# A change to a kernel

A Trainium2 kernel in raw Bass. Each change is traced through the code before it is run; then its result is given, and at the end why.

## The inputs

From the reference program:

~~~python
kernel_name = 'mk_decoder_postln_d2_seqx_r8_528cd2'
~~~

The reference program's inputs, by name, type and shape:

~~~text
x: float32 [16, 64, 128]
ctx_1024: float32 [16, 64, 128]
L0_attn_qkv_w: float32 [128, 384]
L0_attn_qkv_b: float32 [384]
L0_attn_out_w: float32 [128, 128]
L0_attn_out_b: float32 [128]
L0_attn_g_attn: float32 [128]
L0_attn_b_attn: float32 [128]
L0_attn_g1: float32 [128]
L0_attn_b1: float32 [128]
L0_attn_g2: float32 [128]
L0_attn_b2: float32 [128]
L0_attn_w_ctx: float32 [128, 128]
L0_attn_w_x: float32 [128, 128]
L0_attn_b_inl: float32 [128]
L0_attn_ff_w1: float32 [128, 512]
L0_attn_ff_b1: float32 [512]
L0_attn_ff_w2: float32 [512, 128]
L0_attn_ff_b2: float32 [128]
L0_xattn_Wq: float32 [128, 128]
L0_xattn_Wkv: float32 [128, 16]
L0_xattn_Wo: float32 [128, 128]
L0_ffn_w1: float32 [512, 128]
L0_ffn_conv_w: float32 [512, 1, 3]
L0_ffn_conv_b: float32 [512]
L0_ffn_w2: float32 [128, 512]
L1_attn_w_qkv: float32 [16, 3, 128, 64]
L1_attn_w_o: float32 [1024, 128]
L1_xattn_w_q: float32 [128, 128]
L1_xattn_w_k: float32 [128, 128]
L1_xattn_w_v: float32 [128, 128]
L1_xattn_w_o: float32 [128, 128]
L1_ffn_wq: float32 [128, 128]
L1_ffn_wk: float32 [128, 128]
L1_ffn_wv: float32 [128, 128]
L1_ffn_wo: float32 [128, 128]
L1_ffn_w_router: float32 [128, 8]
L1_ffn_wg: float32 [8, 128, 384]
L1_ffn_wu: float32 [8, 128, 384]
L1_ffn_wd: float32 [8, 384, 128]
L1_ffn_g1: float32 [128]
L1_ffn_g2: float32 [128]
~~~

## The kernel

This version passes the check below. Parts that the changes do not touch are left out, as marked.

~~~python
from contextlib import ExitStack, contextmanager
import numpy as np
import concourse.bass as bass
from concourse import mybir
F32 = mybir.dt.float32
BF16 = mybir.dt.bfloat16
F32R = mybir.dt.float32r
U32 = mybir.dt.uint32
ALU = mybir.AluOpType
ACT = mybir.ActivationFunctionType
AX = mybir.AxisListType.X
P = 128
B, S, D = 16, 64, 128
NTOK = B * S
NT = NTOK // P
HALF = NTOK // 2
TH = NT // 2
H, HD = 16, 8
FF = 512
NC = FF // P
NP1, N1 = 8, 64
NE, HID = 8, 384
HC = HID // P
NPAR = 14 + 2 * NC
ROUND = 1.5 * 2.0**23
MASKED = -1e30
# ... lines 27 to 50 stand in the diff
    def line(v):
        return v.rearrange("(a n) -> a n", a=1)
    def row(v):
        return v.rearrange("(a n) -> a n", a=1).to_broadcast([P, v.shape[0]])
    prow = ch["prow"]
    first = [
        (ch["X"][:, :, :], ins["x"].rearrange("(t b) s d -> (b s) t d", b=2)),
        (ch["identf"][:, :], cst["identf"]),
        (ch["wqkv0"][:, :], ins["L0_attn_qkv_w"]),
        (ch["causalf"][:, :], cst["causal"]), (ch["head_of"][:, :], cst["head_of"]),
        (ch["rows"][:, 0, :], row(ins["L0_attn_qkv_b"][2 * D:3 * D])),
    ]
    for n, name in enumerate(["L0_attn_g_attn", "L0_attn_b_attn", "L0_attn_g1", "L0_attn_b1", "L0_attn_g2",
                              "L0_attn_b2", "L0_attn_b_inl", "L0_attn_out_b", "L1_ffn_g1", "L1_ffn_g2"]):
        first.append((prow[n:n + 1, :], line(ins[name])))
    first.append((prow[10:14, :].rearrange("n (b d) -> n b d", b=2),
                  ins["L0_attn_qkv_b"][0:2 * D].rearrange("(n a d) -> n a d", a=1, d=64).to_broadcast([4, 2, 64])))
    first.append((prow[14:14 + NC, :], ins["L0_attn_ff_b1"].rearrange("(c p) -> c p", p=P)))
    first.append((prow[14 + NC:NPAR, :], ins["L0_ffn_conv_b"].rearrange("(c p) -> c p", p=P)))
    later = [
        (ch["wo0"][:, :], ins["L0_attn_out_w"]),
        (ch["rows"][:, 1, :], row(ins["L0_attn_out_b"])),
# ... lines 73 to 75 left out
        (ch["rows"][:, 2, :], row(ins["L0_attn_ff_b2"])),
        (ch["C"][:, :, :], ins["ctx_1024"].rearrange("(t b) s d -> (b s) t d", b=2)),
        (ch["xwq"][:, :], ins["L0_xattn_Wq"]), (ch["xwkv"][:, :], ins["L0_xattn_Wkv"]),
        (ch["xwo"][:, :], ins["L0_xattn_Wo"]),
# ... lines 80 to 86 left out
        (ch["mwq"][:, :], ins["L1_ffn_wq"]), (ch["mwk"][:, :], ins["L1_ffn_wk"]),
        (ch["mwv"][:, :], ins["L1_ffn_wv"]), (ch["mwo"][:, :], ins["L1_ffn_wo"]),
        (ch["wrout"][:, :], ins["L1_ffn_w_router"]),
    ]
    for e in range(2):
        for n, name in enumerate(("L1_ffn_wg", "L1_ffn_wu")):
            later.append((ch["We"][:, e, n * HID:(n + 1) * HID], ins[name][e]))
        later.append((ch["Wd"][:, e, :, :], ins["L1_ffn_wd"][e].rearrange("(c p) d -> p c d", p=P)))
    with ExitStack() as st:
        loaded, small_done, ones_set, turned, kept = stage_semaphores(
            nc, ch, "loaded", "small_done", "ones_set", "turned", "kept")
        psum = ch["psum"]
        block = st.enter_context(stage_block(nc, ch))
        all_loaded = 16 * len(first)
        @block.sync
        def _(sp):
            for dst, src in first[0::2]:
                sp.dma_start(dst, src).then_inc(loaded, 16)
        @block.gpsimd
        def _(pool):
            pool.memset(ch["minus_half"][:, :], -0.5).then_inc(small_done, 1)
# ... lines 108 to 110 left out
            pool.tensor_copy(ch["identb"][:, :], ch["identf"][:, :]).then_inc(small_done, 1)
# ... lines 112 to 114 left out
        def _(act):
            for dst, src in first[1::2]:
                act.dma_start(dst, src).then_inc(loaded, 16)
            act.wait_ge(turned, 1)
            act.activation(ch["params"][:, :], psum[:, 6, 0:NPAR], ACT.Copy).then_inc(kept, 1)
            act.wait_ge(kept, 1)
        @block.vector
        def _(dve):
            dve.memset(ch["ones"][:, :], 1.0).then_inc(ones_set, 1)
            dve.wait_ge(ones_set, 1)
        @block.tensor
        def _(pe):
# ... lines 127 to 166 stand in the diff
                for half in range(2):
# ... lines 168 to 174 stand in the diff
                for half in range(2):
                    act.wait_ge(turned, half + 1)
# ... lines 177 to 184 stand in the diff
                rows = out.rearrange("(t b) s d -> (b s) t d", b=2)
                for half in range(2):
                    sp.wait_ge(normed, TH * (half + 1))
# ... lines 188 to 194 stand in the diff
        return src[:, :].rearrange("p (t b s) -> p b t s", b=2, s=S)[:, b]
    with ExitStack() as st:
# ... lines 197 to 208 stand in the diff
                    mm.then_inc(done, 1)
        @block.tensor
        def _(pe):
            four(pe, (wq, wk), qk_done)
            for half in range(2):
                for i in range(TH):
                    mm = pe.matmul(psum[:, 4 + half, i * P:(i + 1) * P], srckv[:, tile_cols(half * TH + i)], wv,
                                   start=True, stop=True)
                mm.then_inc(v_done, 1)
            if rotated is not None:
# ... lines 219 to 226 stand in the diff
                for n in range(4):
                    act.wait_ge(rot_done, n + 1)
                    act.activation(ch["rot"][:, n, :], psum[:, n, :], ACT.Copy).then_inc(rot_kept, 1)
                act.wait_ge(rot_kept, 4)
            act.wait_ge(qk_kept, 4)
        @block.vector
        def _(dve):
            for half in range(2):
                dve.wait_ge(v_done, half + 1)
                v = ch["V"][:, half * TH:(half + 1) * TH, :]
                p = psum[:, 4 + half, :].rearrange("p (t d) -> p t d", d=D)
                if bias:
                    dve.tensor_tensor(v, p, ch["rows"][:, 0, :].unsqueeze(1).to_broadcast([P, TH, D]), ALU.add)\
# ... lines 240 to 242 left out
            if rotated is not None:
                for n in range(4):
# ... lines 245 to 247 left out
                    dve.tensor_tensor(x, x, ch["cos"][:, :].unsqueeze(1).to_broadcast([P, NT, S]), ALU.mult)\
# ... lines 249 to 251 left out
                    dve.tensor_tensor(x, x, r, ALU.add).then_inc(mixed, 1)
                dve.wait_ge(mixed, 8)
            dve.wait_ge(v_kept, 2)
        if rotated is not None:
            @block.gpsimd
            def _(pool):
                for n in range(4):
                    r = ch["rot"][:, n, :].rearrange("p (t s) -> p t s", s=S)
                    pool.wait_ge(rot_kept, n + 1)
                    pool.tensor_tensor(r, r, ch["sin"][:, :].unsqueeze(1).to_broadcast([P, NT, S]), ALU.mult)\
                        .then_inc(mixed_k, 1)
def small_attention(nc, ch, causal=False, zero_keys=0, loads=()):
    psum = ch["psum"]
    scale = float(HD) ** -0.5
    Qd, Kx, Vd, Pr, Pn, PT, mx, den, rden = (ch[n] for n in ("Qd", "Kx", "Vd", "Pr", "Pn", "PT", "mx", "den", "rden"))
    pad, AT = ch["pad"], ch["AT"]
    with ExitStack() as st:
        (keys_spread, query_placed, scores_done, max_done, pad_max, centred, exp_done, pad_done, sum_done, sum_pad,
         inverse_done, probs_done, turned, turned_kept, values_placed, pv_done, out_kept, arrived) = stage_semaphores(
            nc, ch, "keys_spread", "query_placed", "scores_done", "max_done", "pad_max", "centred", "exp_done",
            "pad_done", "sum_done", "sum_pad", "inverse_done", "probs_done", "turned", "turned_kept",
            "values_placed", "pv_done", "out_kept", "arrived")
        block = st.enter_context(stage_block(nc, ch))
        def rounds(eng, before, step):
            before()
            step(0, 0)
            with eng.Fori(0, NT // 2 - 2) as i:
# ... lines 279 to 284 left out
        if loads:
            @block.sync
            def _(sp):
                for dst, src in loads:
                    sp.dma_start(dst, src).then_inc(arrived, 16)
                sp.wait_ge(arrived, 16 * len(loads))
        @block.gpsimd
        def _(pool):
            def spread_keys(t, s):
                pool.wait_ge(scores_done, t + 1)
                k = ch["KP"][:, :, tile_cols(t, S)]
                pool.tensor_tensor(Kx[:, s, :, :, :], k.unsqueeze(2).to_broadcast([P, 2, 8, S]),
                                   ch["head_of"][:, :].unsqueeze(1).unsqueeze(3).to_broadcast([P, 2, 8, S]),
                                   ALU.mult).then_inc(keys_spread, 1)
            def normalise(t, s):
                pool.wait_ge(inverse_done, t + 1)
                pool.wait_ge(turned, t + 1)
# ... lines 302 to 315 left out
        def _(act):
            def place_query(t, s):
                act.wait_ge(scores_done, t + 1)
                for b in range(2):
                    rows = slice(64 * b, 64 * b + 64)
                    act.activation(Qd[rows, s, :, 64 * b:64 * b + 64], ch["QP"][rows, :, tile_cols(t, S)], ACT.Copy)\
                        .then_inc(query_placed, 1)
            def place_values(t, s):
                act.wait_ge(pv_done, t + 1)
                for b in range(2):
                    for odd in range(2):
                        src = ch["V"][64 * b:64 * b + 64, bass.ds(t, 1), :].rearrange(
                            "p a (g m o d) -> p (a g) m o d", g=4, m=2, o=2)[:, :, :, odd, :]
                        dst = Vd[64 * odd:64 * odd + 64, s, b, :, :].rearrange("p g (a d) -> p g a d", d=HD)
                        act.activation(dst[:, :, odd:odd + 7:6, :], src, ACT.Copy).then_inc(values_placed, 1)
            def exponentials(t, s):
                act.wait_ge(centred, t + 3)
                act.activation(Pr[:, s, :, :], Pr[:, s, :, :], ACT.Exp, scale=scale).then_inc(exp_done, 1)
                if zero_keys:
                    act.activation(pad[:, s, :], mx[:, s, :], ACT.Exp, scale=-scale).then_inc(pad_done, 1)
            def keep_turned(t, s):
                act.wait_ge(turned, t + 3)
# ... lines 338 to 366 left out
        def _(dve):
# ... lines 368 to 375 left out
            def centre(t, s):
                dve.wait_ge(pad_max if zero_keys else max_done, t + 1)
                dve.wait_ge(probs_done, t + 1)
                dve.tensor_tensor(Pr[:, s, :, :], scores_of(s), mx[:, s, :].unsqueeze(2).to_broadcast([P, H, S]),
                                  ALU.subtract).then_inc(centred, 1)
            def invert(t, s):
                dve.wait_ge(exp_done, t + 1)
                dve.tensor_reduce(den[:, s, :], Pr[:, s, :, :], AX, ALU.add).then_inc(sum_done, 1)
                dve.wait_ge(sum_done, t + 1)
                if zero_keys:
                    dve.wait_ge(pad_done, t + 1)
                    dve.scalar_tensor_tensor(out=den[:, s, :], in0=pad[:, s, :], scalar=float(zero_keys),
                                             in1=den[:, s, :], op0=ALU.mult, op1=ALU.add).then_inc(sum_pad, 1)
# ... lines 389 to 402 left out
        def _(pe):
# ... lines 404 to 415 left out
            def turn(t, s):
# ... lines 417 to 421 left out
                mm.then_inc(turned, 1)
# ... lines 423 to 432 left out
            def before():
                pe.sem_inc(scores_done, 2)
                pe.sem_inc(pv_done, 2)
                pe.sem_inc(turned, 2)
# ... lines 437 to 446 left out
def project_add(nc, ch, wo, dst, adds, featT=None, feat_bias=None):
    psum, AT = ch["psum"], ch["AT"]
    with ExitStack() as st:
        proj_done, added, feat_done, feat_kept = stage_semaphores(nc, ch, "proj_done", "added", "feat_done",
                                                                  "feat_kept")
        block = st.enter_context(stage_block(nc, ch))
        @block.tensor
        def _(pe):
            for half in range(2):
                for i in range(TH):
                    mm = pe.matmul(psum[:, half, i * P:(i + 1) * P], AT[:, tile_cols(half * TH + i)], wo,
                                   start=True, stop=True)
                mm.then_inc(proj_done, 1)
            if featT is not None:
                for half in range(2):
                    pe.matmul(psum[:, 2 + half, :], wo, AT[:, half * HALF:(half + 1) * HALF], start=True, stop=True)\
                        .then_inc(feat_done, 1)
        @block.vector
        def _(dve):
            n = 0
            for half in range(2):
                dve.wait_ge(proj_done, half + 1)
                cols = slice(half * TH, (half + 1) * TH)
                cur = psum[:, half, :].rearrange("p (t d) -> p t d", d=D)
                for a in adds:
                    if n and cur is not None and n % len(adds):
                        dve.wait_ge(added, n)
                    term = a[:, cols, :] if len(a.shape) == 3 else a.unsqueeze(1).to_broadcast([P, TH, D])
                    dve.tensor_tensor(dst[:, cols, :], cur, term, ALU.add).then_inc(added, 1)
                    cur = dst[:, cols, :]
                    n += 1
            dve.wait_ge(added, n)
        if featT is not None:
            @block.scalar
            def _(act):
                for half in range(2):
                    act.wait_ge(feat_done, half + 1)
# ... lines 484 to 489 stand in the diff
        w, u, drift, slowed, pulled = (st.enter_context(nc.sbuf_tensor(n, [P, 2, HALF], F32))
                                       for n in ("w", "u", "drift", "slowed", "pulled"))
        pre_done, tanh_done, speed_done, state_done, parts_done, drift_done = (
            stage_semaphores(nc, ch, f"{n}0", f"{n}1") for n in
            ("pre_done", "tanh_done", "speed_done", "state_done", "parts_done", "drift_done"))
        (cleared,) = stage_semaphores(nc, ch, "cleared")
        block = st.enter_context(stage_block(nc, ch))
        def half_of(a, h):
            return a[:, h * HALF:(h + 1) * HALF]
        @block.tensor
        def _(pe):
# ... lines 501 to 508 left out
        def _(act):
            def parts(h, i):
                act.wait_ge(state_done[h], i + 1)
                act.wait_ge(drift_done[h], i + 1)
                act.activation(slowed[:, h, :], w[:, h, :], ACT.Copy, scale=1.0 - dt).then_inc(parts_done[h], 1)
                act.activation(pulled[:, h, :], half_of(xs, h), ACT.Copy, scale=dt * dt).then_inc(parts_done[h], 1)
            def squash(h, i):
                act.wait_ge(pre_done[h], i + 1)
                act.wait_ge(speed_done[h], i + 1)
                act.activation(u[:, h, :], psum[:, h, :], ACT.Tanh, bias=ch["params"][:, 6:7])\
# ... lines 519 to 522 left out
            parts(0, 0)
            with act.Fori(0, steps) as i:
                squash(0, i)
                parts(1, i)
                squash(1, i)
                parts(0, i + 1)
        @block.gpsimd
        def _(pool):
            def drifts(h, i):
                pool.wait_ge(parts_done[h], 2 * i + 2)
                pool.wait_ge(speed_done[h], i + 1)
                pool.tensor_tensor(drift[:, h, :], slowed[:, h, :], pulled[:, h, :], ALU.subtract)\
# ... lines 535 to 543 left out
        def _(dve):
# ... lines 545 to 547 left out
            with dve.Fori(0, steps) as i:
                for h in range(2):
                    dve.wait_ge(tanh_done[h], i + 2)
                    dve.wait_ge(drift_done[h], i + 2)
                    dve.scalar_tensor_tensor(out=w[:, h, :], in0=u[:, h, :], scalar=dt * dt, in1=drift[:, h, :],
                                             op0=ALU.mult, op1=ALU.add).then_inc(speed_done[h], 1)
                    dve.wait_ge(speed_done[h], i + 2)
                    dve.tensor_tensor(half_of(xs, h), half_of(xs, h), w[:, h, :], ALU.add)\
                        .then_inc(state_done[h], 1)
def turn_add(nc, ch, featT, dst, add):
    psum = ch["psum"]
    with ExitStack() as st:
        turned, added = stage_semaphores(nc, ch, "turned", "added")
        block = st.enter_context(stage_block(nc, ch))
        @block.tensor
        def _(pe):
            for half in range(2):
                for i in range(TH):
                    mm = pe.transpose(psum[:, half, i * P:(i + 1) * P], featT[:, tile_cols(half * TH + i)],
                                      ch["identf"][:, :])
                mm.then_inc(turned, 1)
        @block.vector
        def _(dve):
            for half in range(2):
                dve.wait_ge(turned, half + 1)
                cols = slice(half * TH, (half + 1) * TH)
# ... lines 574 to 579 stand in the diff
        hidden = st.enter_context(nc.sbuf_tensor("hidden", [P, NC, NTOK], F32))
        up_done, gelu_done, down_done, rest_done, added = stage_semaphores(
            nc, ch, "up_done", "gelu_done", "down_done", "rest_done", "added")
        absum_done, total_done, scaled, ternary, ctx_turned, ctx_kept, yw_turned, ternary_turned, ready, prepared, w_high = \
            stage_semaphores(nc, ch, "absum_done", "total_done", "scaled", "ternary", "ctx_turned", "ctx_kept",
                             "yw_turned", "ternary_turned", "ready", "prepared", "w_high")
        block = st.enter_context(stage_block(nc, ch))
        @block.tensor
        def _(pe):
            def up(half):
                for c in range(NC):
                    if half:
                        pe.wait_ge(gelu_done, c + 1)
                    pe.matmul(psum[:, c, :], ch["ffw1"][:, c * P:(c + 1) * P], XT[:, half * HALF:(half + 1) * HALF],
                              start=True, stop=True).then_inc(up_done, 1)
            def down(half):
                pe.wait_ge(gelu_done, NC * (half + 1))
                for i in range(TH):
                    for c in range(NC):
                        mm = pe.matmul(psum[:, 4 + half, i * P:(i + 1) * P], hidden[:, c, tile_cols(half * TH + i)],
# ... lines 600 to 602 left out
            for half in range(2):
                for i in range(TH):
                    mm = pe.transpose(psum[:, 6 + half, i * P:(i + 1) * P], ch["C"][:, half * TH + i, :],
                                      ch["identf"][:, :])
# ... lines 607 to 611 left out
            for i in range(4):
                mm = pe.transpose(psum[:, 6, i * P:(i + 1) * P], ch["ywo"][:, i, :], ch["identf"][:, :])
# ... lines 614 to 617 left out
            for m in range(2):
                for c in range(NC):
                    at = m * FF // 2 + c * 64
                    mm = pe.transpose(psum[:, 7, at:at + 64].bitcast(BF16), ch["wtern"][:, m, c * P:(c + 1) * P],
# ... lines 622 to 626 left out
        def _(act):
            def gelu(half):
                for c in range(NC):
                    act.wait_ge(up_done, half * NC + c + 1)
                    act.activation(hidden[:, c, half * HALF:(half + 1) * HALF], psum[:, c, :], ACT.Gelu,
                                   bias=ch["params"][:, 14 + c:15 + c]).then_inc(gelu_done, 1)
            gelu(0)
            for half in range(2):
                act.wait_ge(ctx_turned, half + 1)
                act.activation(ch["CT"][:, half * HALF:(half + 1) * HALF], psum[:, 6 + half, :], ACT.Copy)\
# ... lines 637 to 639 left out
            act.activation(ch["yw"][:, :], psum[:, 6, :], ACT.Copy).then_inc(ready, 1)
# ... lines 641 to 645 left out
        def _(dve):
# ... lines 647 to 650 left out
            dve.tensor_tensor(dst[:, :, :], x0[:, :, :], x2[:, :, :], ALU.add).then_inc(rest_done, 1)
            dve.wait_ge(rest_done, 1)
            dve.tensor_tensor(dst[:, :, :], dst[:, :, :], ch["rows"][:, 2, :].unsqueeze(1).to_broadcast([P, NT, D]),
                              ALU.add).then_inc(rest_done, 1)
# ... lines 655 to 660 left out
            for m, w in enumerate((w1, w2)):
                dve.tensor_scalar(w, w, ch["winv"][:, m:m + 1], ROUND, ALU.mult, ALU.add).then_inc(scaled, 1)
                dve.wait_ge(scaled, 3 + 2 * m)
                dve.tensor_scalar(w, w, -ROUND, 1.0, ALU.add, ALU.min).then_inc(scaled, 1)
# ... lines 665 to 667 left out
            for half in range(2):
                dve.wait_ge(down_done, half + 1)
                cols = slice(half * TH, (half + 1) * TH)
                dve.tensor_tensor(dst[:, cols, :], psum[:, 4 + half, :].rearrange("p (t d) -> p t d", d=D),
                                  dst[:, cols, :], ALU.add).then_inc(added, 1)
            dve.wait_ge(added, 2)
        @block.gpsimd
        def _(pool):
            for m in range(2):
                pool.tensor_copy(ch["xwkr"][:, m, :].rearrange("p (h d) -> p h d", d=HD),
                                 ch["xwkv"][:, m * HD:(m + 1) * HD].unsqueeze(1).to_broadcast([P, H, HD]))\
                    .then_inc(prepared, 1)
            for m, w in enumerate(("mwq", "mwk")):
                src = ch[w][:, :].rearrange("p (h r d) -> p h r d", r=2, d=HD // 2)
                turned = ch["mrot"][:, m, :].rearrange("p (h r d) -> p h r d", r=2, d=HD // 2)
                pool.tensor_scalar(turned[:, :, 0, :], src[:, :, 1, :], -1.0, None, ALU.mult).then_inc(prepared, 1)
                pool.tensor_copy(turned[:, :, 1, :], src[:, :, 0, :]).then_inc(prepared, 1)
# ... lines 685 to 690 left out
def quantize(dve, chain, at, dst, src, tmp, scale, clipped=True):
    dve.tensor_scalar(tmp, src, scale, ROUND, ALU.mult, ALU.add).then_inc(chain, 1)
    dve.wait_ge(chain, at + 1)
    dve.tensor_scalar(tmp, tmp, ROUND + 127.0, ROUND - 128.0, ALU.min, ALU.max).then_inc(chain, 1)
    dve.wait_ge(chain, at + 2)
    return dve.tensor_scalar(dst, tmp, -ROUND, None, ALU.add)
def quantized_ffn(nc, ch, x, dst):
    psum, identf, identb = ch["psum"], ch["identf"], ch["identb"]
    wT = ch["wternT"]
    w1T, w2T = wT[:, 0, :], wT[:, 1, :].rearrange("p (c d) -> p c d", d=D)
    with ExitStack() as st:
        def sb(n, shape, dt=F32):
            return st.enter_context(nc.sbuf_tensor(n, [P, *shape], dt))
# ... lines 704 to 709 left out
        (chain, x_quantized, x_turned, x_kept, rows_done, rows_kept, hid_done, grid_done, centre_done, conv_done,
         silu_done, h_turned, h_quantized, hq_turned, hq_kept, down_done, added) = stage_semaphores(
# ... lines 712 to 714 left out
        block = st.enter_context(stage_block(nc, ch))
# ... lines 716 to 718 left out
        def add_tile(dve, t):
            dve.wait_ge(down_done, t + 1)
            dve.scalar_tensor_tensor(out=dst[:, t, :], in0=psum[:, 6 + t % 2, 0:D], scalar=back[:, 1, t:t + 1],
                                     in1=x[:, t, :], op0=ALU.mult, op1=ALU.add).then_inc(added, 1)
        @block.vector
        def _(dve):
# ... lines 725 to 740 left out
            for u in range(UNITS):
# ... lines 742 to 746 left out
                cols = slice(half * HALF, (half + 1) * HALF)
# ... lines 748 to 753 left out
                dve.scalar_tensor_tensor(out=y[:, :, 1:S], in0=g[:, :, 0:S - 1], scalar=ch["convw"][:, c, 0:1],
                                         in1=y[:, :, 1:S], op0=ALU.mult, op1=ALU.add).then_inc(conv_done, 1)
                dve.wait_ge(conv_done, 2 * u + 1)
                dve.scalar_tensor_tensor(out=y[:, :, 0:S - 1], in0=g[:, :, 1:S], scalar=ch["convw"][:, c, 2:3],
                                         in1=y[:, :, 0:S - 1], op0=ALU.mult, op1=ALU.add).then_inc(conv_done, 1)
# ... lines 759 to 773 left out
            dve.wait_ge(added, NT)
        @block.scalar
        def _(act):
# ... lines 777 to 787 left out
            for u in range(UNITS):
                c, half = divmod(u, 2)
                act.wait_ge(grid_done, u + 1)
                act.activation(mix[:, c, half * HALF:(half + 1) * HALF], grid[:, u % 2, 0:HALF], ACT.Identity,
                               scale=ch["convw"][:, c, 1:2], bias=ch["params"][:, 14 + NC + c:15 + NC + c]).then_inc(centre_done, 1)
# ... lines 793 to 802 left out
        def _(pe):
# ... lines 804 to 820 left out
            def turn_hidden(t):
                pe.wait_ge(silu_done, UNITS - 1 if t < TH else UNITS)
# ... lines 823 to 828 left out
            for t in range(NT):
# ... lines 830 to 840 left out
                if t >= 2:
                    pe.wait_ge(added, t - 1)
# ... lines 843 to 846 left out
def wide_attention(nc, ch, w_qkv, w_o, dst):
    psum, XT = ch["psum"], ch["XT"]
    Pr, PT, mx, den, rden = (ch[n] for n in ("Pr", "PT", "mx", "den", "rden"))
    with ExitStack() as st:
        def sb(n, shape):
            return st.enter_context(nc.sbuf_tensor(n, [P, *shape], F32))
        W, Wo = sb("W", [2, 3, 2, N1]), sb("Wo", [2, D])
        QK, Vp, ctx = sb("QK", [2, 2, NTOK]), sb("Vp", [2, 2, NT, N1]), sb("ctx", [2, NTOK])
        loaded = stage_semaphores(nc, ch, "loaded0", "loaded1")
        loaded_out = stage_semaphores(nc, ch, "loaded_out0", "loaded_out1")
        (qk_done, qk_kept, v_done, v_kept, scores_done, max_done, centred, exp_done, sum_done, inverse_done,
         probs_done, turned, turned_kept, pv_done, ctx_kept, out_done, added) = stage_semaphores(
# ... lines 859 to 861 left out
        (waited,) = stage_semaphores(nc, ch, "waited")
        block = st.enter_context(stage_block(nc, ch))
# ... lines 864 to 886 left out
        def _(pe):
            def project(j, i, s):
                pe.wait_ge(loaded[s], 32 * i + 32)
                pe.wait_ge(ctx_kept, 2 * j + 2)
                for m in range(2):
                    for half in range(2):
                        pe.wait_ge(qk_kept, 4 * j + 2 * m + half + 3)
                        pe.matmul(psum[:, half, :], W[:, s, m, :, :].rearrange("p a n -> p (a n)"),
                                  XT[:, half * HALF:(half + 1) * HALF], start=True, stop=True).then_inc(qk_done, 1)
# ... lines 896 to 902 left out
            def scores(j, s):
# ... lines 904 to 906 left out
                for t in range(NT):
                    for b in range(2):
                        for par in range(2):
                            rows, cols = slice(64 * par, 64 * par + 64), slice(t * P + 64 * b, t * P + 64 * b + 64)
# ... lines 911 to 913 left out
            def turn(j, s):
                pe.wait_ge(probs_done, j + 1)
                pe.wait_ge(added, 2 * j + 2)
# ... lines 917 to 919 left out
                mm.then_inc(turned, 1)
            def values(j, s, ahead):
# ... lines 922 to 925 left out
                for t in range(NT):
                    for b in range(2):
                        for par in range(2):
                            rows = slice(64 * par, 64 * par + 64)
# ... lines 930 to 941 left out
            def before():
# ... lines 943 to 946 left out
                pe.sem_inc(turned, 2)
# ... lines 948 to 962 left out
        def _(act):
            def keep_qk(j, s):
                act.wait_ge(scores_done, j + 1)
                for m in range(2):
                    for half in range(2):
                        act.wait_ge(qk_done, 4 * j + 2 * m + half + 1)
# ... lines 969 to 978 left out
            def exponentials(j, s):
                act.wait_ge(centred, j + 2)
                act.activation(Pr[:, s, :, :], Pr[:, s, :, :], ACT.Exp, scale=float(N1) ** -0.5).then_inc(exp_done, 1)
            def keep_turned(j, s):
                act.wait_ge(turned, j + 3)
# ... lines 984 to 1001 left out
        def _(pool):
            def step(j, i, s, one, two):
                pool.wait_ge(inverse_done, j + 1)
                pool.tensor_tensor(Pr[:, s, :, :], Pr[:, s, :, :], rden[:, s, :].unsqueeze(2).to_broadcast([P, 16, S]),
                                   ALU.mult).then_inc(probs_done, 1)
            pairs(pool, lambda: None, step)
        @block.vector
        def _(dve):
            def centre(j, s):
# ... lines 1011 to 1015 left out
                dve.wait_ge(turned, j + 1)
# ... lines 1017 to 1019 left out
            def before():
                dve.sem_inc(centred, 1)
                dve.sem_inc(ctx_kept, 4)
                dve.sem_inc(added, 2)
                centre(0, 0)
            def step(j, i, s, one, two):
                dve.wait_ge(exp_done, j + 1)
                dve.tensor_reduce(den[:, s, :], Pr[:, s, :, :], AX, ALU.add).then_inc(sum_done, 1)
# ... lines 1028 to 1037 left out
                for half in range(2):
                    rows = dst[:, half * TH:(half + 1) * TH, :]
                    dve.wait_ge(added, 2 * j + half + 1)
                    dve.tensor_tensor(rows, psum[:, 6 + half, :].rearrange("p (t d) -> p t d", d=D), rows, ALU.add)\
                        .then_inc(added, 1)
# ... lines 1043 to 1048 left out
def experts(nc, ch, wg, wu, wd, dst):
    psum, XT, comb = ch["psum"], ch["XT"], ch["comb"]
    W, Wd, WH, WL = ch["We"], ch["Wd"], ch["WH"], ch["WL"]
    with ExitStack() as st:
        def sb(n, shape, dt=F32):
            return st.enter_context(nc.sbuf_tensor(f"{n}_{ch.stage}", [P, *shape], dt))
        XH, XL = sb("XH", [NTOK], F32R), sb("XL", [NTOK], F32R)
        rows = (XH, XL)
        sg, prod = sb("sg", [HC, HALF]), sb("prod", [2, HC, HALF])
        prob, top, at, atf = sb("prob", [NT, NE]), sb("top", [NT, 8]), sb("at", [NT, 8], U32), sb("atf", [NT, 8])
        hi, total, pick, iota = sb("hi", [NT]), sb("total", [NT]), sb("pick", [2, NT, NE]), ch["iota8"]
        loaded = stage_semaphores(nc, ch, "loaded0", "loaded1")
        logits_done, chain, exp_done = stage_semaphores(nc, ch, "logits_done", "chain", "exp_done")
        w_high, w_low, x_high, x_low = stage_semaphores(nc, ch, "w_high", "w_low", "x_high", "x_low")
        gate_done, up_done, silu_done, prod_done, down_done, added = stage_semaphores(
            nc, ch, "gate_done", "up_done", "silu_done", "prod_done", "down_done", "added")
        block = st.enter_context(stage_block(nc, ch))
# ... lines 1066 to 1071 left out
        def parts(high, low, *at):
# ... lines 1073 to 1086 left out
        def _(pool):
            def split(i, s):
                pool.wait_ge(loaded[s], 48 * i)
                pool.tensor_tensor(WH[:, s, :], W[:, s, :], ch["ones"][:, 0:1].to_broadcast([P, 2 * HID]), ALU.mult).then_inc(w_high, 1)
                pool.wait_ge(w_high, 2 * i + s + 1)
                pool.tensor_tensor(WL[:, s, :], W[:, s, :], WH[:, s, :].bitcast(F32), ALU.subtract).then_inc(w_low, 1)
# ... lines 1093 to 1098 left out
        def _(pe):
# ... lines 1100 to 1111 left out
            def down(u, k):
                s = k // 2
                pe.wait_ge(prod_done, 3 * u + 6)
                pe.wait_ge(added, 4 * u + 4)
# ... lines 1116 to 1132 left out
        def _(act):
# ... lines 1134 to 1138 left out
            for half in range(2):
                cols = slice(half * HALF, (half + 1) * HALF)
                act.activation(XH[:, cols], XT[:, cols], ACT.Copy).then_inc(x_high, 1)
# ... lines 1142 to 1147 left out
        def _(dve):
# ... lines 1149 to 1155 left out
            def add(u, i, k):
                half = k % 2
                dve.wait_ge(down_done, u + 3)
                dve.wait_ge(added, 4 * u + 4)
                for i4 in range(TH):
                    t = half * TH + i4
                    dve.scalar_tensor_tensor(out=dst[:, t, :], in0=psum[:, 6 + half, i4 * P:(i4 + 1) * P],
                                             scalar=comb[:, t, bass.ds(2 * i + k // 2, 1)], in1=dst[:, t, :],
                                             op0=ALU.mult, op1=ALU.add).then_inc(added, 1)
            def step(u, i, k, ahead):
                if ahead:
                    multiply(u + 1, (k + 1) % 4)
                add(u, i, k)
            dve.sem_inc(prod_done, 3)
            for half in range(2):
                cols = slice(half * HALF, (half + 1) * HALF)
                dve.wait_ge(x_high, half + 1)
                dve.tensor_tensor(XL[:, cols], XT[:, cols], XH[:, cols].bitcast(F32), ALU.subtract).then_inc(x_low, 1)
# ... lines 1174 to 1185 left out
            own(dve.tensor_tensor(prob[:, :, :], logits, wide(hi[:, :]), ALU.subtract))
            dve.wait_ge(exp_done, 1)
            own(dve.tensor_reduce(total[:, :], prob[:, :, :], AX, ALU.add))
            own(dve.reciprocal(total[:, :], total[:, :]))
            own(dve.tensor_tensor(prob[:, :, :], prob[:, :, :], wide(total[:, :]), ALU.mult))
            own(*[dve.max(top[:, t, :], prob[:, t, :]) for t in range(NT)])
            own(*[dve.max_index(at[:, t, :], top[:, t, :], prob[:, t, :]) for t in range(NT)])
            own(dve.tensor_copy(atf[:, :, :], at[:, :, :]))
            own(dve.tensor_tensor(total[:, :], top[:, :, 0], top[:, :, 1], ALU.add))
            own(dve.reciprocal(total[:, :], total[:, :]))
            for k in range(2):
                own(dve.tensor_tensor(pick[:, k, :, :], wide(atf[:, :, k]),
                                      iota[:, :].unsqueeze(1).to_broadcast([P, NT, NE]), ALU.is_equal))
                own(dve.tensor_tensor(pick[:, k, :, :], pick[:, k, :, :], wide(top[:, :, k]), ALU.mult))
            own(dve.tensor_tensor(pick[:, 0, :, :], pick[:, 0, :, :], pick[:, 1, :, :], ALU.add))
            own(dve.tensor_tensor(comb[:, :, :], pick[:, 0, :, :], wide(total[:, :]), ALU.mult))
            dve.sem_inc(added, 8)
            multiply(0, 0)
            units(dve, step)
def decoder(nc, ins, cst, out):
    with ExitStack() as stack:
        ch = Chip(nc, stack)
        ch.buf["psum"] = stack.enter_context(nc.psum_tensor("psum", [P, 8, 512], F32))
        for name in ("X", "A", "R"):
            ch.sb(name, [NT, D])
        for name in ("XT", "CT", "AT", "LT"):
            ch.sb(name, [NTOK])
        for name in ("QP", "KP"):
            ch.sb(name, [2, HALF])
        ch.sb("V", [NT, D])
        ch.sb("rot", [4, HALF])
        ch.sb("Kx", [2, 2, 8, S])
        ch.sb("Qd", [2, 2, P])
        ch.sb("Vd", [2, 2, 4, 64])
        ch.sb("Pr", [2, H, S])
        ch.sb("Pn", [2, H, S])
# ... lines 1222 to 1231 stand in the diff
        ch.sb("causal", [S], BF16)
        ch.sb("causalf", [S])
        ch.sb("head_of", [8])
        ch.sb("iota8", [NE])
        ch.sb("cos", [S])
        ch.sb("sin", [S])
        ch.sb("wqkv0", [3 * D])
        for name in ("wo0", "wctx", "wx", "xwq", "xwo", "mwq", "mwk", "mwv", "mwo"):
            ch.sb(name, [D])
        ch.sb("xwkv", [2 * HD])
        ch.sb("C", [NT, D])
        ch.sb("We", [2, 2 * HID])
        ch.sb("Wd", [2, HC, D])
        ch.sb("WH", [2, 2 * HID], F32R)
        ch.sb("WL", [2, 2 * HID], F32R)
        ch.sb("xwkr", [2, D])
        ch.sb("ffw1", [FF])
        ch.sb("ffw2", [NC, D])
        ch.sb("bw1", [NC, D])
# ... lines 1251 to 1253 left out
        ch.sb("convw", [NC, 3])
        ch.sb("absum", [2])
        ch.sb("wmean", [2])
        ch.sb("winv", [2])
        ch.sb("ywo", [4, D])
        ch.sb("yw", [4 * D])
        ch.sb("mrot", [2, D])
        ch.sb("wrout", [NE])
        ch.sb("comb", [NT, NE])
        ch.sb("rows", [3, D])
        ch.sb("prow", [P])
        ch.sb("params", [NPAR])
# ... lines 1266 to 1303 stand in the diff
        (added,) = stage_semaphores(nc, ch, "added")
# ... lines 1305 to 1312 stand in the diff
    freqs = np.einsum("i,j->ij", np.arange(S, dtype=np.float32), inv_freq)
    emb = np.concatenate([freqs, freqs], axis=-1)
    return {
        "identf": np.eye(P, dtype=np.float32),
        "causal": np.where(np.arange(S)[None, :] > (p % S)[:, None], MASKED, 0.0).astype(np.float32),
        "head_of": ((p[:, None] // HD) % 8 == np.arange(8)[None, :]).astype(np.float32),
        "iota8": np.tile(np.arange(NE, dtype=np.float32), (P, 1)),
        "cos": np.ascontiguousarray(np.cos(emb).astype(np.float32)[:, p % HD].T),
        "sin": np.ascontiguousarray(np.sin(emb).astype(np.float32)[:, p % HD].T),
    }
def kernel(**inputs):
# ... lines 1324 to 1329 left out
    for group, given in ((ins, inputs), (cst, constants())):
        for name, a in given.items():
            a = _np.ascontiguousarray(a)
            arrays[f"in_{name}_dram"] = a
            group[name] = nc.dram_tensor(f"in_{name}_dram", a.shape, _mybir.dt.from_np(a.dtype),
                                         kind="ExternalInput").ap()
    out = nc.dram_tensor("out_0_dram", (B, S, D), F32, kind="ExternalOutput").ap()
# ... lines 1337 to 1339 left out
~~~

## The check

Each version is built for the chip and then run in the instruction-level simulator with its race detector on. The run must end, and the outputs must be finite and agree with the reference within bounds. A version can fail by a data race, a semaphore race, a deadlock, NaN or inf, wrong values, a read of memory that it has not written, or a refusal by the build. The simulator fills memory that was never written with NaN and refuses most reads of bytes that still belong to an earlier tile.

## Change 1, to the kernel above

~~~diff
--- before.py
+++ after.py
@@ -27,24 +27,37 @@
 class Chip:
     def __init__(self, nc, stack):
         self.nc, self.stack, self.buf = nc, stack, {}
-        self.current, self.past, self.stage = [], [], 0
+        self.current, self.past, self.stage, self.parts, self.block = [], [], 0, 0, None
     def sb(self, name, shape, dt=F32):
         self.buf[name] = self.stack.enter_context(self.nc.sbuf_tensor(name, [P, *shape], dt))
         return self.buf[name]
     def __getitem__(self, name):
         return self.buf[name]
 def stage_semaphores(nc, ch, *names):
-    sems = [nc.alloc_semaphore(f"{n}_{ch.stage}") for n in names]
+    sems = [nc.alloc_semaphore(f"{n}_{ch.stage}_{ch.parts}") for n in names]
+    ch.parts += 1
     ch.current += sems
     return sems
 @contextmanager
 def stage_block(nc, ch):
+    if ch.block is not None:
+        yield ch.block
+        return
     if ch.past:
         nc.clear_and_free_semaphores(ch.past)
     with nc.Block() as block:
         yield block
     ch.past, ch.current = ch.current, []
     ch.stage += 1
+@contextmanager
+def joined_stages(nc, ch):
+    with stage_block(nc, ch) as block:
+        ch.block = block
+        yield
+        ch.block = None
+def half_ready(eng, after, half):
+    if after is not None:
+        eng.wait_ge(after[0], after[1] * (half + 1))
 def tile_cols(t, n=P):
     return bass.ds(t * n, n)
 def load_inputs(nc, ch, ins, cst):
@@ -127,40 +140,51 @@
             pe.wait_ge(loaded, all_loaded)
             pe.transpose(psum[:, 6, 0:NPAR], prow[0:NPAR, :], ch["identf"][0:NPAR, 0:NPAR]).then_inc(turned, 1)
     return later
-def norm(nc, ch, src, dst, featT=None, gain=None, shift=None, eps=1e-5, rms=False, out=None):
+def norm(nc, ch, src, dst, featT=None, gain=None, shift=None, eps=1e-5, rms=False, out=None, after=None):
     psum, par = ch["psum"], ch["params"]
-    mv, rstd, var = ch["mv"], ch["rstd"], ch["var"]
     with ExitStack() as st:
-        stats_done, agg_done, var_done, root_done, normed, turned, stored = stage_semaphores(
-            nc, ch, "stats_done", "agg_done", "var_done", "root_done", "normed", "turned", "stored")
+        def sb(n, shape):
+            return st.enter_context(nc.sbuf_tensor(f"{n}_{ch.stage}_{ch.parts}", [P, *shape], F32))
+        stats, mv, rstd, var = sb("stats", [NT, 6]), sb("mv", [NT, 2]), sb("rstd", [NT]), sb("var", [NT])
+        stats_done, agg_done, var_done, root_done, normed, turned, feat_kept, stored = stage_semaphores(
+            nc, ch, "stats_done", "agg_done", "var_done", "root_done", "normed", "turned", "feat_kept", "stored")
         block = st.enter_context(stage_block(nc, ch))
         @block.vector
         def _(dve):
-            for t in range(NT):
-                dve.bn_stats(ch["stats"][:, t, :], src[:, t, :]).then_inc(stats_done, 1)
-            for t in range(NT):
-                dve.wait_ge(stats_done, t + 1)
-                dve.bn_aggr(mv[:, t, :], ch["stats"][:, t, :]).then_inc(agg_done, 1)
-            dve.wait_ge(agg_done, NT)
-            if rms:
-                dve.tensor_tensor(var[:, :], mv[:, :, 0], mv[:, :, 0], ALU.mult).then_inc(var_done, 1)
-                dve.wait_ge(var_done, 1)
-                dve.scalar_tensor_tensor(out=var[:, :], in0=var[:, :], scalar=eps, in1=mv[:, :, 1], op0=ALU.add,
-                                         op1=ALU.add).then_inc(var_done, 1)
-            else:
-                dve.tensor_scalar(var[:, :], mv[:, :, 1], eps, None, ALU.add).then_inc(var_done, 2)
-            dve.wait_ge(root_done, 1)
-            for t in range(NT):
+            for half in range(2):
+                tiles = range(half * TH, (half + 1) * TH)
+                cols = slice(half * TH, (half + 1) * TH)
+                half_ready(dve, after, half)
+                for t in tiles:
+                    dve.bn_stats(stats[:, t, :], src[:, t, :]).then_inc(stats_done, 1)
+                for t in tiles:
+                    dve.wait_ge(stats_done, t + 1)
+                    dve.bn_aggr(mv[:, t, :], stats[:, t, :]).then_inc(agg_done, 1)
+                dve.wait_ge(agg_done, TH * (half + 1))
                 if rms:
-                    dve.tensor_scalar(dst[:, t, :], src[:, t, :], rstd[:, t:t + 1], None, ALU.mult).then_inc(normed, 1)
+                    dve.tensor_tensor(var[:, cols], mv[:, cols, 0], mv[:, cols, 0], ALU.mult).then_inc(var_done, 1)
+                    dve.wait_ge(var_done, 2 * half + 1)
+                    dve.scalar_tensor_tensor(out=var[:, cols], in0=var[:, cols], scalar=eps, in1=mv[:, cols, 1],
+                                             op0=ALU.add, op1=ALU.add).then_inc(var_done, 1)
                 else:
-                    dve.tensor_scalar(dst[:, t, :], src[:, t, :], mv[:, t, 0:1], rstd[:, t:t + 1], ALU.subtract,
-                                      ALU.mult).then_inc(normed, 1)
+                    dve.tensor_scalar(var[:, cols], mv[:, cols, 1], eps, None, ALU.add).then_inc(var_done, 2)
+            for half in range(2):
+                dve.wait_ge(root_done, half + 1)
+                for t in range(half * TH, (half + 1) * TH):
+                    if rms:
+                        dve.tensor_scalar(dst[:, t, :], src[:, t, :], rstd[:, t:t + 1], None, ALU.mult)\
+                            .then_inc(normed, 1)
+                    else:
+                        dve.tensor_scalar(dst[:, t, :], src[:, t, :], mv[:, t, 0:1], rstd[:, t:t + 1], ALU.subtract,
+                                          ALU.mult).then_inc(normed, 1)
             dve.wait_ge(normed, NT)
         @block.gpsimd
         def _(pool):
-            pool.wait_ge(var_done, 2)
-            pool.tensor_tensor(rstd[:, :], var[:, :], ch["minus_half"][:, :], ALU.pow).then_inc(root_done, 1)
+            for half in range(2):
+                cols = slice(half * TH, (half + 1) * TH)
+                pool.wait_ge(var_done, 2 * half + 2)
+                pool.tensor_tensor(rstd[:, cols], var[:, cols], ch["minus_half"][:, cols], ALU.pow)\
+                    .then_inc(root_done, 1)
         if featT is not None:
             @block.tensor
             def _(pe):
@@ -168,7 +192,7 @@
                     for i in range(TH):
                         t = half * TH + i
                         pe.wait_ge(normed, t + 1)
-                        mm = pe.transpose(psum[:, half, i * P:(i + 1) * P], dst[:, t, :], ch["identf"][:, :])
+                        mm = pe.transpose(psum[:, 6 + half, i * P:(i + 1) * P], dst[:, t, :], ch["identf"][:, :])
                     mm.then_inc(turned, 1)
             @block.scalar
             def _(act):
@@ -177,8 +201,9 @@
                     cols = featT[:, half * HALF:(half + 1) * HALF]
                     scale = par[:, gain:gain + 1] if gain is not None else 1.0
                     bias = par[:, shift:shift + 1] if shift is not None else 0.0
-                    act.activation(cols, psum[:, half, :], ACT.Identity, scale=scale, bias=bias).then_inc(stored, 1)
-                act.wait_ge(stored, 2)
+                    act.activation(cols, psum[:, 6 + half, :], ACT.Identity, scale=scale, bias=bias)\
+                        .then_inc(feat_kept, 1)
+                act.wait_ge(feat_kept, 2)
         if out is not None:
             @block.sync
             def _(sp):
@@ -188,7 +213,8 @@
                     sp.dma_start(rows[:, half * TH:(half + 1) * TH, :], dst[:, half * TH:(half + 1) * TH, :])\
                         .then_inc(stored, 16)
                 sp.wait_ge(stored, 32)
-def small_qkv(nc, ch, wq, wk, wv, srcq, srckv, bias=False, rotated=None):
+    return (normed, TH), (feat_kept, 1)
+def small_qkv(nc, ch, wq, wk, wv, srcq, srckv, bias=False, rotated=None, after=None):
     psum, par = ch["psum"], ch["params"]
     QK = (ch["QP"], ch["KP"])
     def packed(src, b):
@@ -197,12 +223,15 @@
         qk_done, qk_kept, v_done, v_kept, rot_done, rot_kept, mixed, mixed_k = stage_semaphores(
             nc, ch, "qk_done", "qk_kept", "v_done", "v_kept", "rot_done", "rot_kept", "mixed", "mixed_k")
         block = st.enter_context(stage_block(nc, ch))
+        order = (0, 1) if srcq is srckv else (1, 0)
         def four(pe, weights, done, free=None):
-            for m in range(2):
+            for n, m in enumerate(order):
                 src = srcq if m == 0 else srckv
                 for half in range(2):
+                    if m == 0 or srckv is srcq:
+                        half_ready(pe, after, 1)
                     if free is not None:
-                        pe.wait_ge(free, 2 * m + half + 1)
+                        pe.wait_ge(free, 2 * n + half + 1)
                     for b in range(2):
                         mm = pe.matmul(psum[64 * b:64 * b + 64, 2 * m + half, :],
                                        weights[m][:, 64 * half:64 * half + 64], packed(src, b), start=True, stop=True)
@@ -219,8 +248,8 @@
                 four(pe, rotated, rot_done, qk_kept)
         @block.scalar
         def _(act):
-            for n in range(4):
-                act.wait_ge(qk_done, n + 1)
+            for at, n in enumerate((2 * order[0], 2 * order[0] + 1, 2 * order[1], 2 * order[1] + 1)):
+                act.wait_ge(qk_done, at + 1)
                 act.activation(QK[n // 2][:, n % 2, :], psum[:, n, :], ACT.Identity,
                                bias=par[:, 10 + n:11 + n] if bias else 0.0).then_inc(qk_kept, 1)
             if rotated is not None:
@@ -484,6 +513,7 @@
                     act.activation(featT[:, half * HALF:(half + 1) * HALF], psum[:, 2 + half, :], ACT.Identity,
                                    bias=ch["params"][:, feat_bias:feat_bias + 1]).then_inc(feat_kept, 1)
                 act.wait_ge(feat_kept, 2)
+    return added, len(adds)
 def inner_steps(nc, ch, steps=8, dt=0.1):
     psum, xs, ctx = ch["psum"], ch["XT"], ch["LT"]
     with ExitStack() as st:
@@ -574,6 +604,7 @@
                 dve.tensor_tensor(dst[:, cols, :], psum[:, half, :].rearrange("p (t d) -> p t d", d=D),
                                   add[:, cols, :], ALU.add).then_inc(added, 1)
             dve.wait_ge(added, 2)
+    return added, 1
 def gelu_mlp(nc, ch, x0, x2, dst):
     psum, XT = ch["psum"], ch["XT"]
     with ExitStack() as st:
@@ -1222,10 +1253,7 @@
         ch.sb("PT", [2, 8, P])
         for name in ("mx", "den", "rden", "pad"):
             ch.sb(name, [2, H])
-        ch.sb("stats", [NT, 6])
-        ch.sb("mv", [NT, 2])
-        for name in ("rstd", "var", "minus_half"):
-            ch.sb(name, [NT])
+        ch.sb("minus_half", [NT])
         ch.sb("identf", [P])
         ch.sb("identb", [P], BF16)
         ch.sb("ones", [P])
@@ -1266,38 +1294,47 @@
         X, R, A, XT, CT, LT = (ch[n] for n in ("X", "R", "A", "XT", "CT", "LT"))
         later_loads = load_inputs(nc, ch, ins, cst)
         w = ch["wqkv0"]
-        norm(nc, ch, X, R, XT, gain=0, shift=1)
-        small_qkv(nc, ch, w[:, 0:D], w[:, D:2 * D], w[:, 2 * D:3 * D], XT, XT, bias=True)
+        with joined_stages(nc, ch):
+            _, feat = norm(nc, ch, X, R, XT, gain=0, shift=1)
+            small_qkv(nc, ch, w[:, 0:D], w[:, D:2 * D], w[:, 2 * D:3 * D], XT, XT, bias=True, after=feat)
         small_attention(nc, ch, causal=True, loads=later_loads)
-        project_add(nc, ch, ch["wo0"][:, :], A, [X, ch["rows"][:, 1, :]], featT=LT, feat_bias=7)
-        norm(nc, ch, A, R, XT, gain=2, shift=3)
+        with joined_stages(nc, ch):
+            rows = project_add(nc, ch, ch["wo0"][:, :], A, [X, ch["rows"][:, 1, :]], featT=LT, feat_bias=7)
+            norm(nc, ch, A, R, XT, gain=2, shift=3, after=rows)
         inner_steps(nc, ch)
-        turn_add(nc, ch, XT, A, A)
-        norm(nc, ch, A, R, XT, gain=4, shift=5)
+        with joined_stages(nc, ch):
+            rows = turn_add(nc, ch, XT, A, A)
+            norm(nc, ch, A, R, XT, gain=4, shift=5, after=rows)
         gelu_mlp(nc, ch, X, A, R)
-        norm(nc, ch, R, X, XT)
-        small_qkv(nc, ch, ch["xwq"][:, :], ch["xwkr"][:, 0, :], ch["xwkr"][:, 1, :], XT, CT)
+        with joined_stages(nc, ch):
+            _, feat = norm(nc, ch, R, X, XT)
+            small_qkv(nc, ch, ch["xwq"][:, :], ch["xwkr"][:, 0, :], ch["xwkr"][:, 1, :], XT, CT, after=feat)
         small_attention(nc, ch, zero_keys=2 * S)
-        project_add(nc, ch, ch["xwo"][:, :], R, [X])
-        norm(nc, ch, R, X)
+        with joined_stages(nc, ch):
+            rows = project_add(nc, ch, ch["xwo"][:, :], R, [X])
+            norm(nc, ch, R, X, after=rows)
         quantized_ffn(nc, ch, X, R)
         norm(nc, ch, R, X, XT)
         wide_attention(nc, ch, ins["L1_attn_w_qkv"], ins["L1_attn_w_o"], X)
-        norm(nc, ch, X, X, XT)
         yw = ch["yw"]
-        small_qkv(nc, ch, yw[:, 0:D], yw[:, D:2 * D], yw[:, 2 * D:3 * D], XT, CT)
+        with joined_stages(nc, ch):
+            _, feat = norm(nc, ch, X, X, XT)
+            small_qkv(nc, ch, yw[:, 0:D], yw[:, D:2 * D], yw[:, 2 * D:3 * D], XT, CT, after=feat)
         small_attention(nc, ch)
-        project_add(nc, ch, yw[:, 3 * D:4 * D], R, [X])
-        norm(nc, ch, R, X)
-        norm(nc, ch, X, R, XT, gain=8, eps=1e-6, rms=True)
-        small_qkv(nc, ch, ch["mwq"][:, :], ch["mwk"][:, :], ch["mwv"][:, :], XT, XT,
-                  rotated=(ch["mrot"][:, 0, :], ch["mrot"][:, 1, :]))
+        with joined_stages(nc, ch):
+            rows = project_add(nc, ch, yw[:, 3 * D:4 * D], R, [X])
+            rows, _ = norm(nc, ch, R, X, after=rows)
+            _, feat = norm(nc, ch, X, R, XT, gain=8, eps=1e-6, rms=True, after=rows)
+            small_qkv(nc, ch, ch["mwq"][:, :], ch["mwk"][:, :], ch["mwv"][:, :], XT, XT,
+                      rotated=(ch["mrot"][:, 0, :], ch["mrot"][:, 1, :]), after=feat)
         small_attention(nc, ch, causal=True)
-        project_add(nc, ch, ch["mwo"][:, :], R, [X])
-        norm(nc, ch, R, A, XT, gain=9, eps=1e-6, rms=True)
+        with joined_stages(nc, ch):
+            rows = project_add(nc, ch, ch["mwo"][:, :], R, [X])
+            norm(nc, ch, R, A, XT, gain=9, eps=1e-6, rms=True, after=rows)
         experts(nc, ch, ins["L1_ffn_wg"], ins["L1_ffn_wu"], ins["L1_ffn_wd"], R)
-        sum_rows(nc, ch, R, X)
-        norm(nc, ch, R, X, out=out)
+        with joined_stages(nc, ch):
+            rows = sum_rows(nc, ch, R, X)
+            norm(nc, ch, R, X, out=out, after=rows)
         nc.clear_and_free_semaphores(ch.past)
 def sum_rows(nc, ch, dst, add):
     with ExitStack() as st:
@@ -1305,8 +1342,11 @@
         block = st.enter_context(stage_block(nc, ch))
         @block.vector
         def _(dve):
-            dve.tensor_tensor(dst[:, :, :], dst[:, :, :], add[:, :, :], ALU.add).then_inc(added, 1)
-            dve.wait_ge(added, 1)
+            for half in range(2):
+                cols = slice(half * TH, (half + 1) * TH)
+                dve.tensor_tensor(dst[:, cols, :], dst[:, cols, :], add[:, cols, :], ALU.add).then_inc(added, 1)
+            dve.wait_ge(added, 2)
+    return added, 1
 def constants():
     p = np.arange(P)
     inv_freq = 1.0 / 10000.0 ** (np.arange(0, HD, 2, dtype=np.float32) / HD)
~~~

### Trace

1. Hunks in order.
- `Chip` gains `parts` and `block`. Semaphore names gain `_{ch.parts}`. `stage_block` yields an open block if there is one. `joined_stages` and `half_ready` are new.
- `norm`: `stats`, `mv`, `rstd`, `var` become local. Work goes by halves of TH=4 tiles. Transposes move from banks 0/1 to 6/7. `feat_kept` is split from `stored`.
- `small_qkv`: `order`, `half_ready(pe, after, 1)`, and ACT evacuation in the new order.
- `project_add`, `turn_add`, `sum_rows` return (semaphore, count). `sum_rows` splits in two.
- `decoder`: eight joined groups, and the shared statistics buffers go.

2. Counts in `norm`. NTOK=1024, NT=8, TH=4. Half 0: `stats_done` reaches 4 and the waits are 1..4; `agg_done` waits 4. Half 1 waits 5..8, then 8. With rms, `var_done` goes 1, 2, then 3, 4, with own waits 1 and 3; Pool waits 2 and 4. Without rms each half adds 2, again 2 and 4. `root_done` waits 1, 2. `normed` ends at 8. Every wait has its increment, and Pool's slices `[:, cols]` fit `minus_half` [NT]. The `pow` on Pool touches only SBUF. Counts agree.

3. In-place `norm(X, X, XT)`: does normalising half 0 spoil the statistics of half 1? The loop with `bn_stats` covers both halves and waits `agg_done` 8 before the second loop, which is the first to write `dst`. No overlap.

4. `after` counts. `project_add` with two adds increments 2 per half, and `half_ready` waits 2, then 4. With one add: 1, 2. `turn_add`: 1, 2. `sum_rows`: 1, 2. `norm` rows: 4, 8. `feat_kept` waits 1*(1+1)=2. All can be reached by instructions earlier in each engine's program or on another engine that does not wait back, so no cycle appears.

5. Local tensors. In the triple group the first `norm` exits its stack before the second allocates, so both may hold the same bytes. Can the second `bn_stats` overwrite `stats` in use? DVE ended the first with `dve.wait_ge(normed, NT)`, and `normed` follows `root_done` and all `bn_aggr`. Pool's last read of old `var` was met by `root_done` 2. New `rstd` is written only after new `var_done`. Closed by that wait. `small_qkv` allocates no SBUF in printed lines, and the next stage comes after the block.

6. PSUM. `project_add` uses banks 0,1 and with `featT` 2,3; `turn_add` uses 0,1; `norm` uses 6,7; `small_qkv` uses 0..5. Group 7: PE writes bank 0 for Q only after `feat_kept` 2, which depends on `turned`, `normed` and finally the DVE reads of banks 0 and 1 through `added`. PE then writes 4 and 5 with nobody there. The Trainium skill's PSUM page says to guard by bank and quadrant; no bank has two unordered engines here.

7. `order`. For `srcq` XT and `srckv` CT it is (1,0): PE writes banks 2,3, then waits for XT and writes 0,1. ACT walks n=2,3,0,1 with `qk_done` 1..4. Bank n goes to `QK[n // 2][:, n % 2]`, so 2,3 go to KP and 0,1 to QP. Rotated: `srcq is srckv`, order (0,1), `free` 1..4 matches evacuation of banks 0..3. V matmuls read XT after the earlier waits on the same queue. Values hold.

8. Feature buffers. In `turn_add` then `norm`, ACT overwrites XT, which PE transposed. The path is `turned` of `turn_add`, DVE `added`, `normed`, PE, `turned` of `norm`, ACT. Ordered. `project_add(R, [X])` then `norm(R, X)`: X is read and later written on DVE, with `dve.wait_ge(added, n)` between. The triple's write of R by the rms norm follows `normed` 8 of the norm that read R. The output DMA waits `normed` 4 and 8. `sum_rows` has disjoint halves.

9. Semaphore lifetime. The previous form, still used by single stages, calls `stage_semaphores(...)` first and `stage_block` second. There, the new semaphores are allocated while `ch.past` is still held, so `nc.clear_and_free_semaphores(ch.past)` can never clear one the coming block uses. Freed numbers come into use only one whole block later. `joined_stages` enters `stage_block` first. For group 1, `ch.past` holds `loaded`, `small_done`, `ones_set`, `turned`, `kept`. These are cleared and freed, the block opens, and only then does `norm` allocate `stats_done`, `agg_done` and the rest. Can these be the numbers just freed? `alloc_semaphore` may hand them out at once, since nothing holds them.

10. If so, is the clear ordered before the first use? The clear is an instruction on some engine's stream between two blocks. The engines are independent streams joined only by semaphores. In group 1 DVE has no wait before its first `bn_stats(...).then_inc(stats_done, 1)`, since `after` is None. No printed line makes DVE wait for the clear. If the clear sits on another engine, it may land after the increment, losing it, or before; nothing in the kernel settles which. The same shape recurs in the `project_add` groups, where PE's first matmuls have no wait and `proj_done` may take a number just freed. Whether opening a `Block` brings a barrier, and which number the allocator gives first, is not printed. The Trainium skill does not say. The old order of calls was safe without either assumption; the new one needs one of them.

11. Other places. Several bodies for one engine in one block (`@block.vector` in `project_add` and again in `norm`) rely on the builder appending them; not shown. Left-out lines of `quantized_ffn` might name `ch["var"]` or similar; none is printed. Names stay distinct through `ch.parts`, and the triple group holds 4+8+8+8=28 semaphores, few against the 256 on the core, of which some are reserved.

12. Weighing. Dataflow, banks, counts and scratch reuse close. What remains is the loss of the one-block distance between clearing a semaphore and using its number again, met first at the `norm` after `load_inputs`. If freed numbers return at once and block entry is no barrier, the detector should report an increment unordered with a clear. The forecast is a semaphore race, with a pass as the near alternative should the builder separate the two.

Verdict before the run: it fails with a semaphore race (chance of passing: 45 in 100).

### Result

The version failed with a semaphore race.

~~~text
SemaphoreRace: PE (I-162) waits for semaphore $104 normed_1_1 >= 1 but is not ordered after Pool (I-110) (cleared it to 0), which can make it false again: on hardware the wait may pass before that, after it, or never.
~~~

## Trying a fix

Steps 9 and 10 found this fault. Pool I-110 is the clear made on entering `joined_stages`; `norm` in stage 1 then receives freed number $104 as `normed_1_1`, on which PE I-162 waits for 1. The repair tried here is to keep past numbers held while a joined block allocates.

~~~diff
--- before.py
+++ after.py
@@ -40,17 +40,18 @@
     return sems
 @contextmanager
-def stage_block(nc, ch):
+def stage_block(nc, ch, hold=False):
     if ch.block is not None:
         yield ch.block
         return
-    if ch.past:
+    if ch.past and not hold:
         nc.clear_and_free_semaphores(ch.past)
+        ch.past = []
     with nc.Block() as block:
         yield block
-    ch.past, ch.current = ch.current, []
+    ch.past, ch.current = ch.past + ch.current, []
     ch.stage += 1
 @contextmanager
 def joined_stages(nc, ch):
-    with stage_block(nc, ch) as block:
+    with stage_block(nc, ch, hold=True) as block:
         ch.block = block
         yield
~~~

A joined block now clears nothing; the next single stage allocates first and then clears both older lists, so every cleared number again lies one whole block from reuse. A single stage separates all joined groups, and the last clear takes what remains. Around the triple group, 18 + 28 + 18 = 64 semaphores are held, against the 256 on the core, of which some are reserved. The remaining risk is a data race inside a joined block that the first message hid; steps 5 to 8 close the printed paths. Chance of passing: 86 in 100.

The patched version passed the check.

The pass confirms that holding `ch.past` over a joined block removes the reported race; the patched version was not run on a chip. It cures the fault rather than quieting the check, and adds no wait. The joined groups keep their form; the price is that old semaphores stay held until the next plain stage has allocated. The forecast's "triple group" joins four calls; its total of 64 is right. No printed place is left to mend.

## Why change 1 failed

The printed rule, from the message: a wait must be ordered after an earlier clear of its semaphore that can make it false again. Before the change each stage called `stage_semaphores` ahead of `stage_block`, so its new semaphores were already held when the past ones were freed, and a freed number came back only a block later.

The change turned this round for the joined groups, and PE's `pe.wait_ge(normed, t + 1)` has nothing that orders it after the clear. The likely danger is a stale count: PE passes on the old value and transposes `dst` before it is written. The engines are independent streams per the Trainium skill's architecture page, so a chip is exposed too (not run).

The trace in hindsight. The forecast before the run was right. Step 9 decided it, by comparing when numbers are freed and when they are allocated; step 10 tied that to the missing order. Both left the allocator's reuse and the `Block` entry open, and the result settles them for the reported pair. Step 10 looked at DVE's `stats_done` losing an increment, while the pair reported is PE's wait on `normed` and the clear. Step 1 is false in "eight joined groups": `decoder` opens nine. Steps 5 and 11 speak of a triple group and step 8 of "the triple's write", but group 7 joins four calls, as the sum 4+8+8+8 in step 11 shows. Step 11 left open whether several bodies for one engine are appended in one block; the patched version keeps those bodies and passed.

To carry over. When a change moves semaphore allocation after the call that clears and frees old semaphores, check that every engine's first wait or increment on a possibly reused number is ordered after the clear.
